# A change to a kernel

A Trainium2 kernel in raw Bass. Each change is traced through the code before it is run; then its result is given, and at the end why.

## The inputs

From the reference program:

~~~python
kernel_name = 'mk_xattn_ffn_d4_seqx_r8_a664a6'
~~~

The reference program's inputs, by name, type and shape:

~~~text
x: float32 [8, 128, 128]
ctx_1024: float32 [8, 128, 128]
mask_Bx1xSxS2_bk0: bool [8, 1, 128, 128]
L0_xattn_Wq: float32 [128, 128]
L0_xattn_Wk: float32 [128, 128]
L0_xattn_Wv: float32 [128, 128]
L0_xattn_Wo: float32 [128, 128]
L0_ffn_Ws: float32 [128, 8]
L0_ffn_bs: float32 [8]
L0_ffn_W1: float32 [8, 128, 512]
L0_ffn_b1: float32 [8, 512]
L0_ffn_W2: float32 [8, 512, 128]
L0_ffn_b2: float32 [8, 128]
L1_xattn_W_q: float32 [128, 128]
L1_xattn_W_k: float32 [128, 128]
L1_xattn_W_v: float32 [128, 128]
L1_xattn_W_proj: float32 [128, 128]
L1_xattn_b_proj: float32 [128]
L1_ffn_w_gate: float32 [384, 128]
L1_ffn_w_up: float32 [384, 128]
L1_ffn_w_down: float32 [128, 384]
L2_xattn_Wq: float32 [128, 128]
L2_xattn_bq: float32 [128]
L2_xattn_Wkv: float32 [128, 256]
L2_xattn_bkv: float32 [256]
L2_xattn_Wo: float32 [128, 128]
L2_xattn_bo: float32 [128]
L2_ffn_centroids: float32 [8, 128]
L2_ffn_ln_g: float32 [8, 128]
L2_ffn_ln_b: float32 [8, 128]
L2_ffn_W1: float32 [8, 128, 512]
L2_ffn_b1: float32 [8, 512]
L2_ffn_W2: float32 [8, 512, 128]
L2_ffn_b2: float32 [8, 128]
L3_xattn_Wq: float32 [16, 128, 8]
L3_xattn_bq: float32 [16, 8]
L3_xattn_Wk: float32 [16, 128, 8]
L3_xattn_bk: float32 [16, 8]
L3_xattn_Wv: float32 [16, 128, 8]
L3_xattn_bv: float32 [16, 8]
L3_xattn_Wo: float32 [128, 128]
L3_xattn_bo: float32 [128]
L3_ffn_routers: float32 [4, 128, 16]
L3_ffn_W1: float32 [16, 128, 512]
L3_ffn_W2: float32 [16, 512, 128]
~~~

## The kernel

This version passes the check below. Parts that the changes do not touch are left out, as marked.

~~~python
import concourse.bass as bass
from concourse import mybir
from contextlib import ExitStack
F32 = mybir.dt.float32
BF16 = mybir.dt.bfloat16
I32 = mybir.dt.int32
U32 = mybir.dt.uint32
U8 = mybir.dt.uint8
ALU = mybir.AluOpType
ACT = mybir.ActivationFunctionType
AX = mybir.AxisListType
P = 128
B = 8
D = 128
H, DH = 16, 8
ROWS = 16
HC = 8
HV = 4
KB = 4
PHASES = 2 * 8 + 3
F = 512
FC = F // P
QF = 384
QC = QF // P
E8, E16 = 8, 16
SB = 32
NS = P // SB
XG = 8
GS = E16 * SB // P
GD = B * P // SB // NS
NB = GD * NS
NG = GS + GD
NG8 = E8 * SB // P + GD
ORDER = [g for n in range(GS) for g in (n, GS + 2 * n, GS + 2 * n + 1)]
ORDER8 = ORDER[0:3 * (E8 * SB // P)] + list(range(GS + 2 * (E8 * SB // P), NG))
CAP = 128
RW = 2 * P + 4
PAD_ID = B * P
# ... lines 39 to 45 stand in the diff
EPS = 1e-5
MAGIC = 1.5 * 2.0 ** 23
OWN = 4096.0
QMAX = 32767.0
WMAX = 7.0
TINY = 1e-12
class Link:
    def __init__(self, sem):
        self.sem, self.n, self.turn = sem, 0, 0
    def __call__(self, eng, ins):
        ins.then_inc(self.sem, 1)
        self.n += 1
        eng.wait_ge(self.sem, self.turn + self.n)
    def enter(self, i, start, per):
        self.at, self.per, self.turn = self.n, per, (i - start) * per
    def leave(self, turns):
        assert self.n - self.at == self.per, (self.n - self.at, self.per)
        self.n, self.turn = self.at + self.per * turns, 0
class Mix:
    def __init__(self, layer, kind, E, nb, before, par, xt, logits, exps, route):
        self.layer, self.kind, self.E, self.nb = layer, kind, E, nb
        self.before, self.par = before, par
        self.xt, self.logits, self.exps, self.route = xt, logits, exps, route
    def stored(self, j, p):
        return 16 * self.par[p] + 8 * (j - p)
    def all_stored(self, p):
        return 16 * (self.par[p] + (self.nb + 1 - p) // 2)
M0 = Mix(0, "gelu", E8, B, 0, (0, 0), 1, 0, 0, None)
M1 = Mix(2, "relu", E8, NG8, B, None, 5, 1, 1, 0)
MC = [Mix(3, "silu", E16, NG, B + NG8 + NG * i, None, 7, 2, 1 + i, 1 + i) for i in range(NT)]
TIE = -(2.0 ** -25)
def build(nc, a, out):
    ctx = ExitStack()
    with ctx:
        def sb(name, shape, dt=F32):
            return ctx.enter_context(nc.sbuf_tensor(name, shape, dt))
        sems = {}
        def S(name):
            if name not in sems:
                sems[name] = ctx.enter_context(nc.semaphore(name))
            return sems[name]
        def due(n):
            return not (isinstance(n, int) and n <= 0)
        x = sb("x", [P, B, D])
        xn = sb("xn", [P, B, D])
        xnT = sb("xnT", [P, B * P])
        ctxT = sb("ctxT", [P, B * P])
        KT = sb("KT", [P, 2, B, P])
        Va = sb("Va", [P, B, H, DH + 1])
        Qa = sb("Qa", [P, 2, P])
        Mp = sb("Mp", [P, H, ROWS])
        rs = sb("rs", [P, H])
        o_sb = sb("o_sb", [P, D])
        oT = sb("oT", [P, P])
        scr = sb("scr", [P, 3 * QC * B * P])
        PT = [scr[:, 0:2048].rearrange("p (c n) -> p c n", c=2), scr[:, 6144:8192].rearrange("p (c n) -> p c n", c=2)]
        QT = scr[:, 2048:4096].rearrange("p (c b q) -> p c b q", c=2, b=B)
        Km = scr[:, 4096:6144].rearrange("p (u c v k) -> p u c v k", u=KB, c=2, v=2)
        hot = scr[:, 4096:8192].bitcast(BF16).rearrange("p (e b s) -> p e b s", e=E8, b=B)
        probs = scr[:, 4096:5120].rearrange("p (b e k) -> p b e k", b=B, e=E8)
        prob1 = probs[:, :, :, 0]
# ... lines 107 to 112 stand in the diff
        craw = scr[:, 0:B * D].rearrange("p (b d) -> p b d", b=B)
        fill = sb("fill", [P, B, P], BF16)
        spareb = fill[:, 0:4, :].rearrange("p b k -> p (b k)")
        unmasked = sb("unmasked", [P, B], BF16)
        eps1 = sb("eps1", [P, B])
        mask8 = sb("mask8", [P, B, P], U8)
        wq = sb("wq", [P, 4, H, ROWS])
        wk = sb("wk", [P, 4, H, ROWS])
        wv = sb("wv", [P, 4, D])
        wo = sb("wo", [P, 4, D])
        bcol = sb("bcol", [P, 8, 2])
        bv = sb("bv", [P, 2, D])
        bo = sb("bo", [P, 3, D])
        ident = sb("ident", [P, P])
        identb = sb("identb", [P, P], BF16)
        tri = sb("tri", [P, P], BF16)
        ones = sb("ones", [P, P])
        onesb = sb("onesb", [P, P], BF16)
        hmask = sb("hmask", [P, HC])
        hmask4 = sb("hmask4", [P, HV])
        hmask2 = sb("hmask2", [P, 2])
        ind = sb("ind", [P, 2, 2, HC * P], BF16)
        half = sb("half", [P, B])
        spare = sb("spare", [P, 1])
        stats = sb("stats", [P, B, 6])
        mv = sb("mv", [P, B, 2])
        rstd = sb("rstd", [P, B])
        big = sb("big", [P, 4 * E8 * F])
        wraw = big[:, 2 * E8 * F:2 * E8 * F + 1280].rearrange("p (n d) -> p n d", n=10)
        wqr = big[:, 2 * E8 * F + 1280:2 * E8 * F + 2432].rearrange("p (n k) -> p n k", n=3)
        W1 = {0: big[:, 0:E8 * F], 2: big[:, 2 * E8 * F:3 * E8 * F], 3: big[:, 0:E16 * F]}
        W2 = {0: big[:, E8 * F:2 * E8 * F], 2: big[:, 3 * E8 * F:4 * E8 * F], 3: big[:, E16 * F:2 * E16 * F]}
        b1r = sb("b1r", [P, E8, F])
        b2r = sb("b2r", [P, E8, D])
        nb1 = sb("nb1", [P, FC + 1, E8])
        nbd = scr[:, 8320:8320 + GD * (FC + 1) * NS].rearrange("p (q c u) -> p q c u", q=GD, c=FC + 1)
        b28 = sb("b28", [E8, D])
        b2p = sb("b2p", [E8, D])
        lnT = sb("lnT", [P, 2, E8])
        b8 = sb("b8", [E8, F])
        e8w = sb("e8w", [E8, 3, D])
        rw = sb("rw", [P, 2, E8])
        rw16 = sb("rw16", [P, NT, E16])
        bs8 = sb("bs8", [P, E8])
        lg = sb("lg", [P, NG * E16])
        lt = sb("lt", [P, NG * E16])
        ohb = sb("ohb", [P, (NG + 1) * E16], BF16)
        r1 = sb("r1", [P, NG])
        wtop = sb("wtop", [P, NG])
        erev = sb("erev", [P, E16])
        c1 = sb("c1", [P, E16])
        blocks = sb("blocks", [P, E16 + 1])
        before = sb("before", [P, E16 + 1])
        own = sb("own", [P, P], BF16)
        slotf = sb("slotf", [P, NG])
        jrow = sb("jrow", [1, NB])
        iot = scr[:, 8448:8448 + P].bitcast(I32)
        iotp = sb("iotp", [P, 1], I32)
        lanes = sb("lanes", [P, P], BF16)
        row = sb("row", [P, 1])
        tiles = sb("tiles", [P, B])
        rowi = sb("rowi", [P, NG], I32)
        groups = sb("groups", [P, NG], BF16)
        far = sb("far", [P, E16])
        blank = sb("blank", [P, 2, NG], BF16)
        jcmp = scr[0:1, 7040:7040 + NB * E16].rearrange("p (j e) -> p j e", j=NB)
        bef = sb("bef", [1, NB])
        be = sb("be", [1, NB], I32)
        lane = sb("lane", [P, NG], BF16)
        lanesx = sb("lanesx", [P, P, NG], BF16)
# ... lines 183 to 196 left out
        kv = sb("kv", [P, len(BITS)], I32)
# ... lines 198 to 201 left out
        cnt = sb("cnt", [P, 1])
        enough = sb("enough", [P, 1], BF16)
# ... lines 204 to 206 left out
        xn2 = scr[:, 2048:3072].rearrange("p (b d) -> p b d", b=B)
        toki = scr[:, 0:B * P].bitcast(I32)
        tokf = scr[:, 1024:1024 + B * P]
        oh = scr[:, 2048:4096].rearrange("p (a t) -> p a t", a=2)
        ohT = scr[0:E8, 1024:1024 + B * P]
# ... lines 212 to 215 left out
        W1d = [KTf[:, 0:2 * F], KTf[:, 2 * F:4 * F], scr[:, 7296:7296 + 2 * F],
# ... lines 217 to 220 left out
        xsg = scr[:, 0:1024].rearrange("p (a d) -> p a d", a=XG)
        ysg = scr[:, 1024:1024 + NG * D].rearrange("p (a d) -> p a d", a=NG)
        yt = scr[:, 3072:4096].rearrange("p (b d) -> p b d", b=B)
        lane1 = scr[:, 4096:4608].bitcast(BF16).rearrange("p (s b) -> p s b", b=B)
        hsg = scr[:, 4608:5632].rearrange("p (a f) -> p a f", a=2)
        hTg = scr[:, 5632:6656].rearrange("p (a f) -> p a f", a=2)
        group1 = scr[:, 6656:6656 + B * NG // 2].bitcast(BF16).rearrange("p (b g) -> p b g", b=B)
        tokg = scr[:, 6720:6720 + B * NG].bitcast(BF16).rearrange("p (b n g) -> p b n g", b=B, n=2)
        rows = scr[:, 0:NG * RW].rearrange("p (g c) -> p g c", g=NG)
        lanen = scr[:, 3120:3888].bitcast(BF16).rearrange("p (s b) -> p s b", b=NG)
        groupn = scr[:, 3888:3960].bitcast(BF16).rearrange("p (b g) -> p b g", b=NG)
        fromg = scr[:, 3960:4104].bitcast(BF16).rearrange("p (b n g) -> p b n g", b=NG, n=2)
        wg = scr[:, 4104:4320].bitcast(BF16).rearrange("p (b g n) -> p b g n", b=NG, n=3)
# ... lines 234 to 255 left out
        QG, QU, QV = (scr[:, QC * B * P * n:QC * B * P * (n + 1)].rearrange("p (c t) -> p c t", c=QC) for n in range(3))
# ... lines 257 to 259 left out
        psum = ctx.enter_context(nc.psum_tensor("psum", [P, 8, 512], F32))
        bank = [psum[:, n, :] for n in range(8)]
# ... lines 262 to 269 left out
        def pair(u):
            return psum[:, u:u + 2, :].rearrange("p a n -> p (a n)")
# ... lines 272 to 294 left out
        def act_xnT(act, m):
            for n in range(2):
                act.wait_ge(S("xnT_ps"), 2 * m + n + 1)
                act.activation(xnT[:, 512 * n:512 * n + 512], bank[n], ACT.Copy).then_inc(S("xnT_copied"), 1)
        def act_attention(act, L):
# ... lines 300 to 312 left out
            def copy_oU(i):
# ... lines 314 to 316 left out
                act.activation(oU[:, :], bank[6], ACT.Copy).then_inc(S("oU_copied"), 1)
            def copy_oT(i):
                act.wait_ge(S("oT_ps"), n0 + i + 1)
                act.activation(oT[:, :], outs(i)[:, 0:P], ACT.Copy).then_inc(S("oT_copied"), 1)
            copies(KT, "k_ps", "k_copied", 4 + L, range(4))
            for n in range(2):
                act.wait_ge(S("xnT_ps"), 2 * XT[L] + n + 1)
                act.activation(xnT[:, 512 * n:512 * n + 512], bank[6 * n], ACT.Copy).then_inc(S("xnT_copied"), 1)
# ... lines 325 to 370 left out
        def dve_attention(dve, link, L):
# ... lines 372 to 408 left out
            if L == 1:
                dve.wait_ge(S("late_copied"), 6)
# ... lines 411 to 419 left out
            for i in range(B + 2):
                if L == 0 and i == B - 1:
                    dve.wait_ge(S("fill_ready"), 1)
                    with nc.allow_low_precision(reason="a maximum of two values that 16 bits hold"):
# ... lines 424 to 467 left out
        def pe_xnT(pe, m, ready, n):
            for b in range(B):
# ... lines 470 to 472 left out
                ins = pe.transpose(bank[b // 4][:, P * (b % 4):P * (b % 4) + P], xn[:, b, :], ident[:, :])
                if b % 4 == 3:
                    ins.then_inc(S("xnT_ps"), 1)
        def pe_attention(pe, L):
            n0 = B * L
            if L == 1:
# ... lines 479 to 481 left out
                pe.wait_ge(S("late_copied"), 1)
# ... lines 483 to 491 left out
            def phase(p, n):
# ... lines 493 to 508 left out
                if scoring:
                    for s in (n, n + 2):
                        rows = slice(32 * s, 32 * s + 32)
                        ins = pe.matmul(bank[2 * c + s // 2][:, 2 * P * n:2 * P * n + 2 * P], QT[rows, c, i, :],
                                        Km[rows, i % KB, c, :, :].rearrange("p v k -> p (v k)"),
# ... lines 514 to 516 left out
                if weighing:
                    for v in range(2):
                        for s in (1 - n, 3 - n):
                            rows = slice(32 * s, 32 * s + 32)
                            k = P * (2 * (1 - n) + v)
                            ins = pe.matmul(bank[WU + s // 2][:, k:k + P], Km[rows, j % KB, d, v, :], Qa[rows, d, :],
# ... lines 523 to 547 left out
            def turn_maxima(i):
# ... lines 549 to 552 left out
                for c in range(2):
                    ins = pe.transpose(bank[7][:, P * c:P * c + P], Mpf[:, P * c:P * c + P], ident[:, :])
# ... lines 555 to 568 left out
            def turn_outputs(i):
# ... lines 570 to 574 left out
                for g in range(4):
                    ins = pe.transpose(turned(i)[:, P * g:P * g + P], oU[:, P * g:P * g + P], ident[:, :])
                ins.then_inc(S("avs_ps"), 1)
            def out_transpose(i):
                pe.wait_ge(S("o_ready"), n0 + i + 1)
                pe.transpose(outs(i)[:, 0:P], o_sb[:, :], ident[:, :]).then_inc(S("oT_ps"), 1)
# ... lines 581 to 584 left out
            def turn(n):
                for b in HALVES[n]:
                    pe.wait_ge(S("xn_ready"), XR[L] + b + 1)
                    ins = pe.transpose(bank[6 * n][:, P * (b % 4):P * (b % 4) + P], xn[:, b, :], ident[:, :])
# ... lines 589 to 677 left out
        def pe_blocks(pe, m, pick):
            n0 = m.before
            w1, w2 = W1[m.layer], W2[m.layer]
            def tokens(j, p):
# ... lines 682 to 684 left out
                pe.transpose(bank[0][:, 0:P], xs[:, p, :], ident[:, :]).then_inc(S("xsT_ps"), 1)
# ... lines 686 to 690 left out
            def transposes(j):
# ... lines 692 to 694 left out
                for c in range(FC):
                    ins = pe.transpose(bank[2][:, P * c:P * c + P], hs[:, P * c:P * c + P], ident[:, :])
# ... lines 697 to 758 left out
                bias = b2r[:, e, :]
                dve.wait_ge(S("y_ps"), n0 + j + 1)
                if due(j - 1):
                    dve.wait_ge(S("combined"), j - 1)
                dve.wait_ge(S("indices"), j + 1)
                dve.tensor_scalar(oh[:, p, :], tokf, idxf[:, bass.ds(j, 1)], rv[:, bass.ds(j, 1)],
                                  ALU.is_equal, ALU.mult)
                dve.tensor_tensor(ys[:, p, :], bank[3][:, 0:D], bias, ALU.add).then_inc(S("y_ready"), 1)
            def step(j, p, ok):
                if ok(-1):
                    copy_hT(j - 1)
                if ok(1):
                    copy_xsT(j + 1, 1 - p)
                if ok(0):
                    hidden(j)
                if ok(-1):
                    outputs(j - 1, 1 - p)
                if 0 <= j < E8 - 4:
                    hots(j + 4)
                if 0 <= j < E8 - 3:
                    chosen(j + 3)
            steps(m.nb, -1, m.nb + 1, step)
        def pe_logits(pe, k, router, E, tiles=range(B)):
            for b in tiles:
                if b % 4 == 0:
                    pe.wait_ge(S("xnT_copied"), 2 * k.xt + b // 4 + 1)
                ins = pe.matmul(bank[4][:, E * b:E * b + E], xnT[:, P * b:P * b + P], router, start=True, stop=True)
            if b == B - 1:
                ins.then_inc(S("logits"), 1)
        def pe_counts(pe, k, E):
            pe.wait_ge(S("onehot"), k.route + 1)
            pe_prefix(pe, E, own_marked=True).then_inc(S("counts"), 1)
        def pe_prefix(pe, E, own_marked=False):
            pe.matmul(bank[5][:, 0:B * E], tri[:, :], ohb[:, 0:B * E], start=True, stop=False)
            if own_marked:
                pe.matmul(bank[5][:, 0:B * E], own[:, :], ohb[:, 0:B * E], start=False, stop=False)
            for b in range(B - 1):
                n = B - 1 - b
                pe.matmul(bank[5][:, E * b + E:B * E].rearrange("p (b e) -> p b e", b=n), onesb[:, :],
                          ohb[:, E * b:E * b + E].unsqueeze(1).to_broadcast([P, n, E]),
                          start=False, stop=b == B - 2)
            for b in range(B):
                ins = pe.matmul(bank[5][:, 256:256 + E], onesb[:, :], ohb[:, E * b:E * b + E],
                                start=b == 0, stop=b == B - 1)
            return ins
        def dve_softmax(dve, link, k, E, bias=None):
            v = lambda t: t[:, 0:B * E].rearrange("p (b e) -> p b e", b=B)
            dve.wait_ge(S("logits"), k.logits + 1)
            if bias is None:
                link(dve, dve.tensor_copy(lg[:, 0:B * E], bank[4][:, 0:B * E]))
            else:
                link(dve, dve.tensor_tensor(v(lg), v(bank[4]), bias.unsqueeze(1).to_broadcast([P, B, E]), ALU.add))
            link(dve, dve.tensor_reduce(r1[:, 0:B].unsqueeze(2), v(lg), AX.X, ALU.max))
            dve.tensor_tensor(v(lg), v(lg), r1[:, 0:B].unsqueeze(2).to_broadcast([P, B, E]), ALU.subtract
                              ).then_inc(S("logits_shifted"), 1)
            dve.wait_ge(S("logits_exp"), k.exps + 1)
            link(dve, dve.tensor_reduce(r1[:, 0:B].unsqueeze(2), v(lt), AX.X, ALU.add))
            link(dve, dve.reciprocal(r1[:, 0:B], r1[:, 0:B]))
            r1w = r1[:, 0:B].unsqueeze(2).to_broadcast([P, B, E]).unsqueeze(3).to_broadcast([P, B, E, ROWS])
            return dve.tensor_tensor(probs, v(lt).unsqueeze(3).to_broadcast([P, B, E, ROWS]), r1w, ALU.mult)
        def act_softmax(act, k, E):
            act.wait_ge(S("logits_shifted"), k.exps + 1)
            act.activation(lt[:, 0:B * E], lg[:, 0:B * E], ACT.Exp).then_inc(S("logits_exp"), 1)
        def pe_choice(pe):
            pe_xnT(pe, 1, "xn_ready", B)
            unread(pe, 5, 3)
            pe_logits(pe, M0, rw[:, 0, :], E8)
            pe_later_weights(pe)
            pe.wait_ge(S("probs"), 1)
            for b in range(B):
# ... lines 829 to 834 stand in the diff
                ins = pe.matmul(bank[2 + b // 4][:, P * (b % 4):P * (b % 4) + P], fill[:, b, :], identb[:, :], start=True, stop=True)
            ins.then_inc(S("late_ps"), 1)
            pe.wait_ge(S("tokens_numbered"), 2)
            pe.wait_ge(S("late_copied"), 5)
            for r in range(len(BITS)):
# ... lines 840 to 845 stand in the diff
            pe.transpose(bank[4][:, P:2 * P], low.bitcast(F32).to_broadcast([P, P]), ident[:, :]
                         ).then_inc(S("pick_ps"), 1)
            pe.wait_ge(S("late_copied"), 6)
            pe.wait_ge(S("pick_step"), 2)
            pe_prefix(pe, E16).then_inc(S("pick_ps"), 1)
            pe.wait_ge(S("tokens_numbered"), 3)
            def pick(e):
                pe.wait_ge(S("pick_step"), e + 3)
                if e > 1:
                    pe.wait_ge(S("indices"), e - 1)
                for b in range(B):
                    ins = pe.matmul(bank[5 - e % 2][:, 320 + 5 * e:325 + 5 * e], hot[:, e, b, :], tv[:, e, b, :],
                                    start=b == 0, stop=b == B - 1)
                ins.then_inc(S("pick_ps"), 1)
            for e in range(3):
                pick(e)
                if e > 0:
                    unread(pe, 3, 4 * e)
            pe.wait_ge(S("sums_clear"), 1)
            pe_blocks(pe, M0, pick)
# ... lines 866 to 872 stand in the diff
                last = dve.tensor_scalar(kvm[:, r:r + 1], kv[:, r + 1:r + 2], -2.0 ** BITS[r], None, ALU.add)
            link(dve, last)
            rows = psum[:, 6:8, :].rearrange("p a n -> p (a n)")
# ... lines 876 to 884 stand in the diff
                test(r, limit)
                if r > 0:
                    link(dve, dve.scalar_tensor_tensor(lowf[:, 0:1], digit(r - 1), -2.0 ** BITS[r - 1], lowf[:, 0:1], ALU.add, ALU.add))
                link(dve, dve.tensor_tensor(lowf[:, 1:2], lowf[:, 0:1], kvm[:, r:r + 1], ALU.add))
                dve.wait_ge(S("digit_ps"), r + 1)
                link(dve, dve.tensor_tensor(cand, digit(r), lowf[:, 1:2], ALU.add))
                limit = cand
            r = WHOLE
            test(r, cand)
            link(dve, dve.scalar_tensor_tensor(lowf[:, 0:1], digit(r - 1), -2.0 ** BITS[r - 1], lowf[:, 0:1], ALU.add, ALU.add))
            link(dve, dve.tensor_scalar(lowf[:, 1:2], lowf[:, 0:1], -2.0 ** BITS[r], None, ALU.add))
            dve.wait_ge(S("digit_ps"), r + 1)
            link(dve, dve.tensor_tensor(low, digit(r), lowf[:, 1:2], ALU.add))
            link(dve, dve.tensor_tensor(cand, low, kv[:, r + 1:r + 2], ALU.bitwise_or))
            for r in range(WHOLE + 1, len(BITS)):
                test(r, cand)
                if r + 1 < len(BITS):
                    link(dve, dve.tensor_tensor(base, low, kv[:, r + 1:r + 2], ALU.bitwise_or))
                dve.wait_ge(S("digit_ps"), r + 1)
                link(dve, dve.tensor_scalar(delta, digit(r), -2.0 ** BITS[r], None, ALU.add))
                if r + 1 < len(BITS):
                    link(dve, dve.tensor_tensor(cand, base, delta, ALU.bitwise_or))
                    link(dve, dve.tensor_tensor(low, low, delta, ALU.bitwise_or))
                else:
                    dve.tensor_tensor(low, low, delta, ALU.bitwise_or).then_inc(S("pick_step"), 1)
            dve.memset(psum[:, 6:8, :], 0.0).then_inc(S("sums_clear"), 1)
            over = ohb[:, 0:B * E16].rearrange("p (b g e) -> p b g e", b=B, g=2)
            dve.wait_ge(S("pick_ps"), 1)
            limits = bank[4][:, P:2 * P].rearrange("p (e k) -> p e k", e=E8)[:, :, 0].unsqueeze(1).to_broadcast([P, B, E8])
            dve.tensor_tensor(over[:, :, 0, :], prob1, limits, ALU.is_gt)
            dve.tensor_tensor(over[:, :, 1, :], prob1, limits, ALU.is_equal).then_inc(S("pick_step"), 1)
            dve.wait_ge(S("pick_ps"), 2)
            ahead = bank[5][:, 0:P].rearrange("p (b g e) -> p b g e", b=B, g=2)
            link(dve, dve.tensor_scalar(c1[:, 0:E8], bank[5][:, 256:256 + E8], -1.0, float(CAP), ALU.mult, ALU.add))
            need = c1[:, 0:E8].unsqueeze(1).to_broadcast([P, B, E8])
            dve.tensor_tensor(ties[:, 0], ahead[:, :, 1, :], need, ALU.min)
            link(dve, dve.tensor_tensor(ties[:, 1], ahead[:, :, 1, :], need, ALU.is_lt))
            dve.tensor_tensor(ties[:, 1], ties[:, 1], over[:, :, 1, :], ALU.mult)
            link(dve, dve.scalar_tensor_tensor(ties[:, 0], ties[:, 0], 2.0 * P, ahead[:, :, 0, :], ALU.add, ALU.add))
            link(dve, dve.tensor_tensor(ties[:, 1], ties[:, 1], over[:, :, 0, :], ALU.add))
            link(dve, dve.scalar_tensor_tensor(ties[:, 2], ties[:, 1], -2.0 * P, ties[:, 0], ALU.mult, ALU.add))
            def hots(e):
                for b in range(B):
                    ins = dve.tensor_scalar(hot[:, e, b, :], lanes[:, :], ties[:, 2, b, e:e + 1], None, ALU.is_equal)
                ins.then_inc(S("pick_step"), 1)
            def chosen(e):
                c = bank[5 - e % 2][:, 320 + 5 * e:325 + 5 * e]
                dve.wait_ge(S("pick_ps"), e + 3)
                dve.tensor_reduce(idxf[:, e:e + 1], c[:, 0:2], AX.X, ALU.add)
                dve.tensor_reduce(rv[:, e:e + 1], c[:, 2:5], AX.X, ALU.add)
                dve.tensor_scalar(idx[:, e:e + 1], c[:, 0:1], c[:, 1:2], None, ALU.add).then_inc(S("indices"), 1)
            dve.wait_ge(S("tokens_numbered"), 3)
            for e in range(4):
                hots(e)
                if e > 0:
                    chosen(e - 1)
            dve_blocks(dve, link, M0, hots, chosen)
            dve.wait_ge(S("combined"), M0.nb)
            def add(n):
                xv = x[:, 4 * n:4 * n + 4, :].rearrange("p b d -> p (b d)")
                dve.tensor_tensor(xv, xv, bank[6 + n], ALU.add).then_inc(S("x_combined"), 1)
                dve.wait_ge(S("x_combined"), n + 1)
            sum_and_normalise(dve, link, XL[1], add)
        def pool_choice(pool, link):
            def gather(j):
                p = j % 2
                if due(j - 1):
                    pool.wait_ge(S("xsT_ps"), j - 1)
                pool.indirect_dma_start(xs[:, p, :], None, xn_d[:, :], bass.IndirectOffsetOnAxis(idx[:, j:j + 1], 0)
                                        ).then_inc(S(f"gathered{p}"), 16)
            pool.wait_ge(S("fill_ready"), 2)
            link(pool, pool.tensor_scalar(eps1[:, :], unmasked[:, :], -2.0 ** 20, EPS, ALU.mult, ALU.add))
            link(pool, pool.iota(toki, [[1, B * P]], 0, 0))
            pool.tensor_copy(tokf, toki).then_inc(S("tokens_numbered"), 1)
            pool.tensor_copy(same.rearrange("p (e k) -> p e k", e=HC), hmask[:, :].unsqueeze(2).to_broadcast([P, HC, ROWS])
                             ).then_inc(S("tokens_numbered"), 1)
            pool.tensor_scalar(tv[:, :, :, 0], blank[:, 0, 0:B].unsqueeze(1).to_broadcast([P, E8, B]), float(B * P), None,
                               ALU.subtract)
            pool.tensor_copy(tv[:, :, :, 1], row[:, 0:1].unsqueeze(2).to_broadcast([P, E8, B]))
            pool.wait_ge(S("probs"), 1)
            p = prob1.rearrange("p b e -> p e b")
            link(pool, pool.tensor_copy(tv[:, :, :, 2], p))
            link(pool, pool.tensor_tensor(prest, p, tv[:, :, :, 2], ALU.subtract))
            link(pool, pool.tensor_copy(tv[:, :, :, 3], prest))
            link(pool, pool.tensor_tensor(prest, prest, tv[:, :, :, 3], ALU.subtract))
            pool.tensor_copy(tv[:, :, :, 4], prest).then_inc(S("tokens_numbered"), 1)
            pool.wait_ge(S("xn_stored"), 16)
            for j in range(B):
                pool.wait_ge(S("indices"), j + 1)
                gather(j)
        def dve_quantised_weights(dve, link):
            v = wqr[:, :, :].rearrange("p n (k i) -> p (n k) i", i=32)
            wide = lambda t: t[:, :].unsqueeze(2).to_broadcast([P, 36, 32])
            flat = wqr[:, :, :].rearrange("p n k -> p (n k)")
            dve.wait_ge(S("ld_wqr"), 48)
            link(dve, dve.tensor_reduce(wsc[:, :].unsqueeze(2), v, AX.X, ALU.max, apply_absolute_value=True))
            link(dve, dve.tensor_scalar(wsc[:, :], wsc[:, :], 1.0 / WMAX, TINY, ALU.mult, ALU.max))
            link(dve, dve.reciprocal(wrc[:, :], wsc[:, :]))
            link(dve, dve.tensor_tensor(v, v, wide(wrc), ALU.mult))
            link(dve, dve.tensor_scalar(flat, flat, WMAX, -WMAX - 1.0, ALU.min, ALU.max))
            link(dve, dve.tensor_scalar(flat, flat, MAGIC, MAGIC, ALU.add, ALU.subtract))
            dve.tensor_tensor(v, v, wide(wsc), ALU.mult).then_inc(S("wq4"), 1)
        def pe_later_weights(pe):
            pe.wait_ge(S("ld_wt"), 64)
            for n in range(4):
                ins = pe.transpose(bank[2][:, P * n:P * n + P], wraw[:, 6 + n, :], ident[:, :])
            ins.then_inc(S("late_ps"), 1)
            pe.wait_ge(S("ld_e8w"), 48)
            for n in range(3):
                ins = pe.transpose(bank[3][:, E8 * n:E8 * n + E8], e8w[:, n, :], ident[0:E8, 0:E8])
            ins.then_inc(S("late_ps"), 1)
            pe.wait_ge(S("wq4"), 1)
            pe.wait_ge(S("xnT_copied"), 4)
            for n in range(3):
                for t in range(QC):
                    ins = pe.transpose(bank[[0, 1, 5][n]][:, P * t:P * t + P], wqr[:, n, P * t:P * t + P], ident[:, :])
                ins.then_inc(S("late_ps"), 1)
        def act_later_weights(act):
            act.wait_ge(S("late_ps"), 1)
            for n, dst in enumerate((wq[:, 1, :, 0:DH], wk[:, 1, :, 0:DH])):
                act.activation(dst, bank[2][:, P * n:P * n + P].rearrange("p (h d) -> p h d", h=H), ACT.Copy)
            act.activation(wv[:, 1, :], bank[2][:, 2 * P:3 * P], ACT.Copy)
            act.activation(wo[:, 1, :], bank[2][:, 3 * P:4 * P], ACT.Copy).then_inc(S("late_copied"), 1)
            act.wait_ge(S("late_ps"), 2)
            act.activation(lnT[:, :, :].rearrange("p n e -> p (n e)"), bank[3][:, 0:2 * E8], ACT.Copy)
            act.activation(nb1[:, FC, :], bank[3][:, 0:E8], ACT.Copy)
            act.activation(rw[:, 1, :], bank[3][:, 2 * E8:3 * E8], ACT.Copy).then_inc(S("late_copied"), 1)
            for n in range(3):
# ... lines 1013 to 1018 stand in the diff
            return qs[:, k, :] if k < 3 else qo[:, k - 3, :]
        def dve_scale(dve, link, k, unit=None):
            if unit is not None:
                link(dve, dve.tensor_scalar(am[:, 4:5], unit, 1.0 / QMAX, None, ALU.mult))
            dst = scale_of(k)
            dve.wait_ge(S("max_all_ps"), k + 1)
            link(dve, dve.tensor_reduce(am[:, 5:6], bank[7][:, 0:P], AX.X, ALU.max))
            by = 1.0 / QMAX if unit is None else am[:, 4:5]
            link(dve, dve.tensor_scalar(dst[:, 0:1], am[:, 5:6], by, TINY, ALU.mult, ALU.max))
            ins = dve.reciprocal(dst[:, 1:2], dst[:, 0:1])
            if unit is not None:
                link(dve, ins)
                ins = dve.tensor_scalar(dst[:, 1:2], dst[:, 1:2], unit, None, ALU.mult)
            ins.then_inc(S("q_scale"), 1)
            dve.wait_ge(S("q_scale"), k + 1)
            return dst
        def pe_scale(pe, k):
            pe.wait_ge(S("row_max"), k + 1)
            pe.matmul(bank[7][:, 0:P], am[:, 6:7].to_broadcast([P, P]), ident[:, :], start=True, stop=True
                      ).then_inc(S("max_all_ps"), 1)
        def dve_quantised(dve, link):
            dve.memset(magic, MAGIC)
            dve.memset(unmagic, -MAGIC)
            dve.wait_ge(S("xn_ready"), 32)
            dve.tensor_reduce(am[:, 6:7], xn[:, :, :].rearrange("p b d -> p (b d)"), AX.X, ALU.max,
                              apply_absolute_value=True).then_inc(S("row_max"), 1)
            qx = dve_scale(dve, link, 0)
            h0, h1 = xnT[:, 0:512], xnT[:, 512:1024]
            dve.wait_ge(S("xnT_ps"), 7)
            link(dve, dve.tensor_scalar(h0, bank[0], qx[:, 1:2], MAGIC, ALU.mult, ALU.add))
            dve.tensor_scalar(h0, h0, MAGIC, None, ALU.subtract).then_inc(S("xnT_copied"), 1)
            dve.wait_ge(S("act_scaled"), 1)
            dve.tensor_scalar(h1, h1, MAGIC, None, ALU.subtract).then_inc(S("xnT_copied"), 1)
            def row_max_products(which):
                for n in range(6):
                    dve.wait_ge(S("gu_ps"), 6 * which + n + 1)
                    c, k, h = GU[n] if which == 0 else GU[n // 2 + 3 * (n % 2)]
                    last = dve.tensor_reduce(rs[:, n:n + 1], bank[k], AX.X, ALU.max, apply_absolute_value=True)
                link(dve, last)
                dve.tensor_reduce(am[:, 6:7], rs[:, 0:6], AX.X, ALU.max).then_inc(S("row_max"), 1)
            row_max_products(0)
            qg = dve_scale(dve, link, 1, qx[:, 0:1])
            dve.tensor_scalar(QG[:, 0, :].rearrange("p (h n) -> p h n", h=2), psum[:, PAIRS[0], :], qg[:, 1:2], MAGIC,
                              ALU.mult, ALU.add).then_inc(S("gate_taken"), 1)
            dve.wait_ge(S("gate_taken"), 1)
            dve.tensor_scalar(QG[:, 0, :], QG[:, 0, :], MAGIC, None, ALU.subtract).then_inc(S("gate_taken"), 1)
            row_max_products(1)
            qu = dve_scale(dve, link, 2, qx[:, 0:1])
            for c in range(QC):
                v = QV[:, c, :]
                dve.wait_ge(S("gate_scaled"), c + 1)
                link(dve, dve.scalar_tensor_tensor(v, v, 65535.0, QG[:, c, :], ALU.min, ALU.mult))
                last = dve.tensor_reduce(rs[:, c:c + 1], v, AX.X, ALU.max, apply_absolute_value=True)
            link(dve, last)
            dve.tensor_reduce(am[:, 6:7], rs[:, 0:QC], AX.X, ALU.max).then_inc(S("row_max"), 1)
            link(dve, dve.tensor_scalar(rs[:, 8:9], qg[:, 0:1], 2.0 ** -16, None, ALU.mult))
            qv = dve_scale(dve, link, 3, rs[:, 8:9])
            for c in range(QC):
                v = QV[:, c, :]
                if c == 0:
                    link(dve, dve.tensor_scalar(v, v, qv[:, 1:2], MAGIC, ALU.mult, ALU.add))
                else:
                    dve.wait_ge(S("act_scaled"), c + 1)
                dve.wait_ge(S("up_whole"), c + 1)
                ins = dve.scalar_tensor_tensor(v, v, MAGIC, QU[:, c, :], ALU.subtract, ALU.mult)
                link(dve, ins)
                last = dve.tensor_reduce(rs[:, c:c + 1], v, AX.X, ALU.max, apply_absolute_value=True)
            link(dve, last)
            dve.tensor_reduce(am[:, 6:7], rs[:, 0:QC], AX.X, ALU.max).then_inc(S("row_max"), 1)
            link(dve, dve.tensor_tensor(rs[:, 9:10], qv[:, 0:1], qu[:, 0:1], ALU.mult))
# ... lines 1089 to 1098 left out
        def act_quantised(act):
# ... lines 1100 to 1107 left out
            for c in range(1, QC):
                act.activation(QG[:, c, :].rearrange("p (h n) -> p h n", h=2), psum[:, PAIRS[c], :], ACT.Identity,
# ... lines 1110 to 1122 left out
            for c in range(QC):
                act.activation(QU[:, c, :].rearrange("p (h n) -> p h n", h=2), psum[:, PAIRS[c], :], ACT.Identity,
# ... lines 1125 to 1127 left out
            act.activation(b1rows, bank[6][0:E8, :], ACT.Copy).then_inc(S("b1_copied"), 1)
            act.wait_ge(S("b1_folded_ps"), 2)
            act.activation(nb1[:, 0:FC, :], b1p, ACT.Copy, scale=-1.0)
            act.wait_ge(S("b1z_clear"), 1)
            act.activation(b1z[:, :, :, E8 - 1], b1p, ACT.Copy).then_inc(S("b1_copied"), 1)
# ... lines 1133 to 1142 left out
            act.activation(b2p[:, :], bank[6][0:E8, P:P + D], ACT.Copy).then_inc(S("b2_folded"), 1)
# ... lines 1144 to 1155 left out
        def pe_quantised(pe):
            def fold_b1_rows():
                y = bank[6][0:E8, :]
                pe.matmul(y, ident[0:E8, 0:E8], b8[:, :], start=True, stop=False)
# ... lines 1160 to 1164 left out
            def turn_b1():
                pe.wait_ge(S("b1_copied"), 1)
                for c in range(FC):
                    ins = pe.matmul(bank[6][:, E8 * c:E8 * c + E8], b1rows[:, P * c:P * c + P], ident[0:E8, 0:E8],
                                    start=True, stop=True)
                ins.then_inc(S("b1_folded_ps"), 1)
            def fold_b2(experts):
                y = bank[6][0:E8, P:P + D]
                for e in experts:
                    if e == 0:
                        pe.wait_ge(S("b1_copied"), 2)
                        pe.matmul(y, ident[0:E8, 0:E8], b28[:, :], start=True, stop=False, skip_group_check=True)
# ... lines 1177 to 1191 left out
            pe.wait_ge(S("late_copied"), 5)
# ... lines 1193 to 1267 left out
        def sp_rows(sp, li):
            for g in range(NG):
                sp.wait_ge(S("y_ready"), chain_group(li, g) + 1)
                sp.dma_start(rows_to[li][P * g:P * g + P, :], rows[:, g, :]).then_inc(S("rows_stored"), 16)
        def act_stage(act, li, d):
# ... lines 1273 to 1277 left out
            for u, e in enumerate(staged_experts(mybir.EngineType.Activation, li, d)):
                ins = act.activation(W2d[d % len(W2d)][:, F * u:F * u + F], W2[k.layer][:, bass.ds(e * F, F)], ACT.Copy)
# ... lines 1280 to 1293 left out
        def act_routed(act):
            act_xnT(act, M1.xt)
            for n in range(2):
                act.wait_ge(S("ohT_ps"), n + 1)
                act.activation(ohT[:, 512 * n:512 * n + 512], bank[6 + n][0:E8, :], ACT.Copy).then_inc(S("ohT_copied"), 1)
            for n, dst in enumerate((hs, hT)):
                act.wait_ge(S("bias_ps"), n + 1)
                act.activation(dst[:, :], bank[6 + n], ACT.Copy).then_inc(S("bias_copied"), 1)
            act.wait_ge(S("ld_e2"), 16 * (1 + FC))
            def hidden(g):
# ... lines 1304 to 1307 left out
                act.activation(hsg[:, g % 2, :], bank[1 + g % 2], ACT.Copy).then_inc(S("h_ready"), 1)
            def outputs(g):
                act.wait_ge(S("y_ps"), chain_group(-1, g) + 1)
                act.activation(ysg[:, g, :], bank[[5, 7][g % 2]][:, 0:D], ACT.Copy).then_inc(S("y_ready"), 1)
            act_steps(act, -1, hidden, outputs)
        def act_layer(act, li):
# ... lines 1314 to 1328 left out
            def outputs(g):
# ... lines 1330 to 1332 left out
                act.activation(rows[:, g, 0:D], bank[[5, 7][g % 2]][:, 0:D], ACT.Copy,
# ... lines 1334 to 1370 left out
        def pool_layer(pool, link, li):
# ... lines 1372 to 1382 left out
            def gather(g):
# ... lines 1384 to 1386 left out
                pool.indirect_dma_start(rows[:, g, :], None, rows_from[li][:, :],
                                        bass.IndirectOffsetOnAxis(rowi[:, q:q + 1], 0)
                                        ).then_inc(S(f"rows_in{g % XG}"), 16)
            def numbers(g0):
                for g in range(g0, g0 + 4):
                    pool.wait_ge(S(f"rows_in{g % XG}"), rows_in(li, g))
                link(pool, pool.tensor_copy(tok[:, g0:g0 + 4], rows[:, g0:g0 + 4, 2 * D]))
            def scatter(g):
                pool.wait_ge(S("y_ready"), chain_group(li, g) + 1)
                pool.indirect_dma_start(out.rearrange("b p d -> (b p) d"), bass.IndirectOffsetOnAxis(tok[:, g:g + 1], 0),
                                        rows[:, g, 0:D], None, bounds_check=B * P - 1, oob_is_err=False
# ... lines 1398 to 1418 left out
            link(pool, pool.tensor_scalar(padded[:, :], rows[:, :, 2 * D], PAD_ID - 0.5, 100.0, ALU.is_ge, ALU.mult))
# ... lines 1420 to 1422 left out
        def dve_slots(dve, link, nt, E, rank, totals):
# ... lines 1424 to 1431 left out
            link(dve, dve.scalar_tensor_tensor(v(lg), v(rank), OWN + SB, over(c1), ALU.is_ge, ALU.mult))
# ... lines 1433 to 1529 left out
        def dve_choose(dve, link, li, part, tiles):
# ... lines 1531 to 1543 left out
            link(dve, dve.scalar_tensor_tensor(cut(ranked), cut(lg), TIE, reversed_ids, ALU.is_ge, ALU.mult))
            link(dve, dve.tensor_reduce(best.unsqueeze(2), cut(ranked), AX.X, ALU.max))
            return dve.scalar_tensor_tensor(cut(ohb), wide, E16 + 0.5, cut(ranked), ALU.min, ALU.is_equal)
        def dve_layer(dve, link, li):
# ... lines 1548 to 1567 left out
            def sum_output(g):
                dve.wait_ge(S("y_ps"), chain_group(li, g) + 1)
                dve.scalar_tensor_tensor(rows[:, g, 0:D], bank[[5, 7][g % 2]][:, 0:D], wslot[:, ORDER[g]:ORDER[g] + 1],
                                         rows[:, g, D:2 * D], ALU.mult, ALU.add).then_inc(S("y_ready"), 1)
# ... lines 1572 to 1593 left out
            with nc.allow_low_precision(reason="the sum of two whole numbers, written as a row's number"):
# ... lines 1595 to 1642 left out
        def pe_turn_hidden(pe, li, g):
# ... lines 1644 to 1647 left out
            for c in range(FC):
                ins = pe.transpose(bank[[3, 6][g % 2]][:, P * c:P * c + P], hsg[:, g % 2, P * c:P * c + P], ident[:, :])
# ... lines 1650 to 1666 left out
        def pe_tokens(pe, li, g, buffer):
            pe.wait_ge(S(f"rows_in{g % XG}"), rows_in(li, g))
            pe.wait_ge(S("xsT_copied"), chain_group(li, g))
            pe.transpose(bank[0][:, 0:P], buffer, ident[:, :]).then_inc(S("xsT_ps"), 1)
        def pe_routed(pe):
            k = M1
            for n in range(2):
                for b in range(4 * n, 4 * n + 4):
# ... lines 1675 to 1677 left out
                    ins = pe.transpose(bank[n][:, P * (b % 4):P * (b % 4) + P], xn[:, b, :], ident[:, :])
# ... lines 1679 to 1718 left out
        def pe_layer(pe, li):
# ... lines 1720 to 1722 left out
            def turn_rows(g):
                n = chain_group(li, g)
                pe.wait_ge(S("y_ready"), n + 1)
                pe.transpose(bank[[5, 7][g % 2]][:, P:2 * P], rows[:, g, 0:D], ident[:, :]).then_inc(S("yT_ps"), 1)
# ... lines 1727 to 1734 left out
            if li == 0:
                for n in range(2):
                    for b in range(4 * n, 4 * n + 4):
                        pe.wait_ge(S("xn_ready"), 8 * B + b + 1)
                        ins = pe.transpose(bank[n][:, P * (b % 4):P * (b % 4) + P], xn[:, b, :], ident[:, :])
# ... lines 1740 to 1775 left out
            pe_tokens(pe, li, 0, rows[:, 0, 0:D])
            for t in range(NG + 1):
# ... lines 1778 to 1781 left out
                if t + 1 < NG:
                    pe_tokens(pe, li, t + 1, rows[:, t + 1, 0:D])
# ... lines 1784 to 1887 left out
        def _(pool):
# ... lines 1889 to 1894 left out
            link(pool, pool.memset(ident[:, :], 0.0))
            pool.affine_select(out=ident[:, :], in_=ident[:, :], compare_op=ALU.not_equal, fill=1.0,
# ... lines 1897 to 1910 left out
            link(pool, pool.affine_select(out=hmask[:, :], in_=hmask[:, :], compare_op=ALU.is_ge, fill=0.0, base=0,
                                          pattern=[[-ROWS, HC]], channel_multiplier=1))
            link(pool, pool.affine_select(out=hmask[:, :], in_=hmask[:, :], compare_op=ALU.is_ge, fill=0.0,
                                          base=ROWS - 1, pattern=[[ROWS, HC]], channel_multiplier=-1))
# ... lines 1915 to 1917 left out
            pool.tensor_copy(identb[:, :], ident[:, :]).then_inc(S("consts"), 1)
# ... lines 1919 to 1922 left out
            pool.iota(iotp[:, :], [[0, 1]], 0, 1)
# ... lines 1924 to 1929 left out
            pool.tensor_copy(row[:, :], iotp[:, :])
            pool_attention(pool, 0, range(KB))
            pool.tensor_scalar(blank[:, 0, :], iot[:, 0:NG], float(P), float(B * P), ALU.mult, ALU.add)
            pool.tensor_copy(blank[:, 1, :], iotp[:, 0:1].to_broadcast([P, NG]))
# ... lines 1934 to 1977 left out
        def _(act):
# ... lines 1979 to 1981 left out
            for n in range(2):
                act.wait_ge(S("ctx_ps"), n + 1)
                act.activation(ctxT[:, 512 * n:512 * n + 512], bank[n], ACT.Copy).then_inc(S("ctx_copied"), 1)
            act.wait_ge(S("bcol_ps"), 1)
            act.activation(bcol[:, :, :].rearrange("p n c -> p (n c)"), bank[2][:, 0:16], ACT.Copy
# ... lines 1987 to 2025 left out
        def _(pe):
            pe.wait_ge(S("ident_ready"), 1)
            pe.wait_ge(S("ld_ctx"), 16)
            for b in range(B):
                ins = pe.transpose(bank[b // 4][:, P * (b % 4):P * (b % 4) + P], craw[:, b, :], ident[:, :])
# ... lines 2031 to 2034 left out
            pe.transpose(bank[2][:, 0:2 * 8], brow[:, :, :].rearrange("p h r -> p (h r)"), ident[0:2 * 8, 0:2 * 8]
# ... lines 2036 to 2076 left out
~~~

## The check

Each version is built for the chip and then run in the instruction-level simulator with its race detector on. The run must end, and the outputs must be finite and agree with the reference within bounds. A version can fail by a data race, a semaphore race, a deadlock, NaN or inf, wrong values, a read of memory that it has not written, or a refusal by the build. The simulator fills memory that was never written with NaN and refuses most reads of bytes that still belong to an earlier tile.

## Change 1, to the kernel above

~~~diff
--- before.py
+++ after.py
@@ -39,7 +39,8 @@
 OLD = [B, NG, NG, NG]
 FIRST = NG - 3
 NT = 4
-BITS = [26, 22, 18, 14, 10, 6, 2, 0]
+BITS = [26, 22, 18, 16, 12, 8, 4, 0]
+SHORT = 3
 WHOLE = 5
 FILL = -(2.0 ** 100)
 SCALE = float(DH) ** -0.5
@@ -107,6 +108,7 @@
         same = scr[:, 9152:9216].bitcast(BF16)
         above = scr[:, 8192:8704].bitcast(BF16)
         tv = scr[:, 8704:8704 + E8 * B * 5 // 2].bitcast(BF16).rearrange("p (e b n) -> p e b n", e=E8, b=B)
+        upper = scr[:, 6144:6656].bitcast(BF16)
         prest = scr[:, 8896:8896 + B * E8].rearrange("p (e b) -> p e b", e=E8)
         ties = scr[:, 8960:8960 + 3 * B * E8].rearrange("p (n b e) -> p n b e", n=3, b=B)
         brow = scr[0:2 * 8, 4096:4096 + P].rearrange("p (h r) -> p h r", h=HC)
@@ -829,6 +831,11 @@
                 ins = pe.transpose(bank[6 + b // 4][:, P * (b % 4):P * (b % 4) + P],
                                    probs[:, b, :, :].rearrange("p e k -> p (e k)"), ident[:, :])
             ins.then_inc(S("probsT"), 1)
+            pe.wait_ge(S("late_copied"), 4)
+            for b in range(B):
+                ins = pe.transpose(bank[b // 4][:, P * (b % 4):P * (b % 4) + P],
+                                   probs[:, b, :, :].rearrange("p e k -> p (e k)"), ident[:, :])
+            ins.then_inc(S("probsT"), 1)
             pe.wait_ge(S("fill_ready"), 2)
             pe.wait_ge(S("late_copied"), 2)
             for b in range(B):
@@ -840,6 +847,8 @@
                 pe.wait_ge(S("enough"), r + 1)
                 pe.matmul(bank[4 + r % 2][:, 400 + r:401 + r], same[:, :], enough[:, :], start=True, stop=True
                           ).then_inc(S("digit_ps"), 1)
+                if r == 0:
+                    pe.wait_ge(S("upper_ready"), 1)
                 if r + 1 < len(BITS):
                     unread(pe, 0, 4)
             pe.wait_ge(S("pick_step"), 1)
@@ -866,7 +875,7 @@
         def dve_choice(dve, link):
             dve_softmax(dve, link, M0, E8, bs8[:, :]).then_inc(S("probs"), 1)
             for r, bit in enumerate(BITS):
-                dve.tensor_scalar(kv[:, r:r + 1], iotp[:, :], ROWS - 1 if r + 1 < len(BITS) else 3, bit,
+                dve.tensor_scalar(kv[:, r:r + 1], iotp[:, :], 3 if r == SHORT else ROWS - 1, bit,
                                   ALU.bitwise_and, ALU.logical_shift_left)
             link(dve, dve.memset(lowf[:, 0:1], 0.0))
             for r in range(WHOLE):
@@ -876,9 +885,11 @@
             digit = lambda r: bank[4 + r % 2][:, 400 + r:401 + r]
             dve.wait_ge(S("probsT"), 1)
             def test(r, limit):
-                link(dve, dve.tensor_scalar(above, rows, limit.bitcast(F32), None, ALU.is_ge, ALU.add,
+                if 0 < r <= SHORT:
+                    dve.wait_ge(S("upper_ready"), 1)
+                link(dve, dve.tensor_scalar(above, upper if 0 < r <= SHORT else rows, limit.bitcast(F32), None, ALU.is_ge, ALU.add,
                                             accum_out=cnt[:, :]))
-                dve.tensor_scalar(enough[:, :], cnt[:, :], CAP - 0.5, 0.25 if r + 1 == len(BITS) else 2.0 ** BITS[r],
+                dve.tensor_scalar(enough[:, :], cnt[:, :], CAP - 0.5, 2.0 ** (BITS[r] - 2 if r == SHORT else BITS[r]),
                                   ALU.is_ge, ALU.mult).then_inc(S("enough"), 1)
             limit = kv[:, 0:1]
             for r in range(WHOLE):
@@ -1013,6 +1024,9 @@
                 act.wait_ge(S("late_ps"), n + 3)
                 act.activation(wqT[:, n, :], bank[[0, 1, 5][n]][:, 0:QF], ACT.Copy).then_inc(S("late_copied"), 1)
         def act_keep(act):
+            act.wait_ge(S("probsT"), 2)
+            act.activation(upper, psum[:, 0:2, :].rearrange("p a n -> p (a n)").bitcast(BF16).rearrange(
+                "p (n two) -> p n two", two=2)[:, :, 1], ACT.Copy).then_inc(S("upper_ready"), 1)
             act.wait_ge(S("late_ps"), 6)
             act.activation(keepT[:, :, :], psum[:, 2:4, :].rearrange("p a (b q) -> p (a b) q", b=4), ACT.Copy, scale=-1.0 / FILL, bias=1.0).then_inc(S("late_copied"), 1)
         def scale_of(k):
~~~

### Trace

1. The diff, hunk by hunk.
 - `BITS` becomes [26, 22, 18, 16, 12, 8, 4, 0], and `SHORT = 3` is new.
 - `upper` is new: `scr[:, 6144:6656]` as BF16, 1024 elements.
 - `pe_choice` waits `late_copied` 4, transposes `probs` again into banks 0 and 1, and increments `probsT` a second time.
 - In the digit loop PE waits `upper_ready` 1 at r = 0, before `unread(pe, 0, 4)`.
 - The `kv` mask 3 moves from the last column to column `SHORT`.
 - `test` reads `upper` for r = 1..3, and the weight 2^(bit-2) moves to r = 3.
 - `act_keep` first waits `probsT` 2, copies the high halves of banks 0 and 1 to `upper`, and increments `upper_ready`.

2. Do the new digits cover the same bits? Four bits each at 26, 22 and 18, two bits at 16, then four each at 12, 8, 4 and 0 give bits 0 to 29 without gap or overlap. The old list covered 0 to 29 too, with its two-bit digit at 0. Bit 30 is not needed for a probability of at most 1 (0x3F800000).

3. Is the weight right at the short digit? `same` sums the 16 rows of one expert. With mask 15 each k occurs once, so the sum is (d+1)·2^bit. With mask 3 each k of 0..3 occurs four times, and the weight 2^14 gives 4(d+1)·2^14 = (d+1)·2^16. The decoder subtracts `2.0 ** BITS[3]` = 2^16, leaving d·2^16. At r = 7 the weight is now 2^0 with mask 15, and `delta` subtracts 1. These powers of two are exact in the BF16 `enough`.

4. Is the fp32 arithmetic still exact up to `WHOLE = 5`? The Trainium skill's VectorE page says integers pass through fp32 and are exact only below 2^24. Here the values are below about 2^30 but are multiples of a power of two. At r = 4 they are multiples of 2^12, and `cand` for r = 5 is a multiple of 2^8, so 22 bits. `low` at r = 5 is also a multiple of 2^8. The negative `kvm` entries are (k<<22)-2^26, (k<<18)-2^22, (k<<16)-2^18, (k<<12)-2^16 and (k<<8)-2^12, all short. After that, `cand = low | kv[6]` with k<<4. At r = 6 `base` takes `kv[7]` = k, `delta` is d·16, and the OR is disjoint. At r = 7 `low |= delta`. This is exact.

5. Does comparing truncated probabilities change a count? For r = 1, 2, 3 the limits are multiples of 2^22, 2^18 and 2^16, so their low 16 bits are zero. For nonnegative floats the bit order is the value order, and x ≥ limit exactly when x with its low half cleared is ≥ limit. r = 0 and r ≥ 4 still read `rows`, the full fp32 in banks 6 and 7. The counts are unchanged.

6. Does the copy deliver the high half? `psum[:, 0:2, :]` flattens to 1024 words, or 2048 BF16, and `[:, :, 1]` takes the odd halves, which are the high ones in a little-endian word, giving [P, 1024]. The destination has 512·2 = 1024 elements. The PSUM page of the Trainium skill allows ScalarE to read any dtype at a multiple of its element size, so an address two bytes past a word is legal. The output lies in SBUF, so the four-byte PSUM write rule does not apply. BF16 to fp32 to BF16 loses nothing.

7. Are banks 0 and 1 free at the second transpose? `pe_later_weights` fills bank 0 (n = 0), bank 1 (n = 1) and bank 5 (n = 2). `act_later_weights` increments `late_copied` to 1 and 2 for banks 2 and 3, to 3 for bank 0, to 4 for bank 1 and to 5 for bank 5. The wait for 4 covers both. The older `xnT` contents were behind `xnT_copied` 4. Transposes for b = 0..3 fill bank 0 at columns 0, 128, 256, 384; b = 4..7 fill bank 1. Every word read is written.

8. Can PE overwrite bank 0 or 1 while ACT reads? After the second increment PE writes banks 2 and 3 (`fill`), then bank 4 column 400. Next stands `if r == 0: pe.wait_ge(S("upper_ready"), 1)`, ahead of `unread(pe, 0, 4)`. The body of `unread` is left out, but whatever it writes in bank 0 follows the copy. `pe_blocks` uses bank 0 later still. DVE reads banks 4 to 7 in this window and ACT reads 0 and 1, so no bank is shared.

9. Who else owns `scr[:, 6144:6656]`? `PT[1]` covers 6144:8192 during attention. ACT writes `upper` only after `probsT` 2, a PE transpose later than the attention matmuls, and matmuls complete in program order per the Trainium skill's TensorE page. `hot` covers 4096:8192, 512 words per expert, so `upper` is exactly e = 4. `hots(4)` is issued on DVE in the step j = 0 of `dve_blocks`, long after test(3), whose result was passed through `link`. `probs` ends at 5120 and `Km` at 6144; `above` starts at 8192. Some uses of the aliases are in left-out lines and cannot be checked.

10. Does the second read of `probs` meet an overwrite? `hots(0)` writes 4096:4608. DVE has by then waited `upper_ready` 1, which follows `probsT` 2, which follows those transposes. Pool only reads `prob1` meanwhile. Ordered.

11. Is `upper` written before DVE reads it? `if 0 < r <= SHORT: dve.wait_ge(S("upper_ready"), 1)` precedes each such read. test(0) needs only `probsT` 1 and banks 6 and 7, as before.

12. Is there a cycle? DVE at r = 1 needs ACT's copy, the copy needs `probsT` 2, and that needs `late_copied` 4 from `act_later_weights`. Those copies need `late_ps` 4, issued by PE before it waits for `probs`, and `wq4`, which PE already required there. In `act_keep` the next wait is `late_ps` 6, which PE increments after `probsT` 2, so the new wait asks nothing stronger of PE. PE's `upper_ready` wait stands after the digit matmul for r = 0, so `digit_ps` 1 is not withheld. The ACT call order is left out, but the old `late_copied` waits of 5 and then 6 imply `act_later_weights` before `act_keep`. What ACT runs directly before `act_keep` is not shown.

13. Are the semaphores clean? In the printed lines both `probsT` increments come from PE in order, and `upper_ready` has one increment. A threshold has one meaning.

14. Weighing: digits, weights, operand legality, bank reuse and ordering all close. The riskiest new access is ACT's read of banks 0 and 1 against PE's `unread` into bank 0, closed by `pe.wait_ge(S("upper_ready"), 1)` at r = 0. What remains is unseen uses of the scratch range and the ACT order. The forecast is a pass.

Verdict before the run: it passes the check (chance of passing: 86 in 100).

### Result

The version passed the check. It also gave the right result on a Trainium2 chip.

## Why change 1 passed

A near version failed with a data race:

~~~text
PsumBankConflict: PSUM bank conflict (core 0): PE WRITE(psum) and the earlier Activation READ(psum) both use PSUM bank 0, partitions 0-31, and nothing orders them: the earlier instruction is Activation instruction #62 and engine PE is only synchronized with Activation instructions through #61.
Prior Instruction I-1106 : ACT Activation wait:S[probsT]>=2 out=[dt.bfloat16@scr_set+12288:[[18432, 128], [1, 1024]]] in=[dt.bfloat16@psum_set+1:[[8192, 128], [2, 1024]], 0, 1, 0] func=ActivationFunctionType.Copy  update:S[upper_ready]++1
[cut]
~~~

From that version to this one:

~~~diff
--- before.py
+++ after.py
@@ -848,4 +848,6 @@
                 pe.matmul(bank[4 + r % 2][:, 400 + r:401 + r], same[:, :], enough[:, :], start=True, stop=True
                           ).then_inc(S("digit_ps"), 1)
+                if r == 0:
+                    pe.wait_ge(S("upper_ready"), 1)
                 if r + 1 < len(BITS):
                     unread(pe, 0, 4)
~~~

The weak place is bank 0. PE transposes `probs` there a second time, and ACT reads banks 0 and 1 into `upper` after `probsT` 2. PE meanwhile goes on to the digit loop, where `unread(pe, 0, 4)` follows the r = 0 matmul.

The last two waits of PE before that call are for `late_copied` 5 and `enough` 1. The first is reached before `act_keep` starts. The second comes from `test(0, limit)`, which reads `rows` and does not wait for `upper_ready`. Neither orders the copy.

The near version lacked the wait. Its message names a PE write and the ACT read of bank 0, printed as `wait:S[probsT]>=2`, input `psum_set+1` with step 2. PE was synchronized with ACT only through #61, and the copy is #62. The PE write is likely the one made by `unread`, whose body is not printed.

`pe.wait_ge(S("upper_ready"), 1)` at r = 0 orders it. Later trips need no such line: `enough` 2 comes after DVE's own wait for `upper_ready` in `test(1, cand)`.

The bank rule comes from the message. The PSUM page of the Trainium skill agrees: a TensorE write and a ScalarE read meeting in one bank and quadrant collide.

The values hold because the r = 1 to 3 limits are multiples of 2^16, so dropping the low halves changes no count.

The trace in hindsight. The forecast was right. Step 8 decided it: it asks whether PE can overwrite bank 0 while ACT reads, and closes this with the added wait ahead of `unread(pe, 0, 4)`. The near version's message bears it out.

Step 8 treated the left-out body of `unread` as a possible bank 0 write; the message makes that likely. Step 9 left open the uses of 6144:6656 in lines not printed, and step 12 left open the ACT order before `act_keep`. The pass settles both for the simulator: no race and no deadlock was reported. The correct chip result is separate evidence that the run ends with right values there.

To carry over. When a change gives another engine a new read of a PSUM bank, find the writer's next touch of that bank, fillers such as `unread` included, and check that a wait already met by then covers that read and not only the same engine's earlier instructions.
